# A change to a kernel

A Trainium2 kernel in raw Bass. Each change is traced through the code before it is run; then its result is given, and at the end why.

## The inputs

The reference program's inputs, by name, type and shape:

~~~text
x: float32 [64, 32, 512]
itok_B_0_15: int32 [64]
itok_B_6_15: int32 [64]
itok_Bx16_0_63: int32 [64, 16]
itok_B_207_1644: int32 [64]
L0_cond_weights: float32 [16, 32, 32]
L1_cond_base_weight: float32 [512, 512]
L1_cond_base_bias: float32 [512]
L1_cond_lora_A_w: float32 [32, 16, 512]
L1_cond_lora_B_w: float32 [32, 512, 16]
L2_cond_Wq: float32 [4096, 512]
L2_cond_Wk: float32 [1024, 512]
L2_cond_Wv: float32 [1024, 512]
L2_cond_Wo: float32 [512, 4096]
L2_cond_q_norm_w: float32 [128]
L2_cond_k_norm_w: float32 [128]
L2_cond_k_cache: float32 [64, 32, 8, 128]
L2_cond_v_cache: float32 [64, 32, 8, 128]
L3_cond_weights: float32 [16, 32, 32]
~~~

## The kernel

This version passes the check below. Parts that the changes do not touch are left out, as marked.

~~~python
from contextlib import ExitStack
import concourse.bass as bass
import numpy as np
from concourse import mybir
F32 = mybir.dt.float32
F32R = mybir.dt.float32r
I32 = mybir.dt.int32
ALU = mybir.AluOpType
ACT = mybir.ActivationFunctionType
B, C, T = 64, 32, 512
D, HQ, HK = 128, 32, 8
REP = HQ // HK
PAGES, PSIZE, NPP = 64, 32, 16
L = NPP * PSIZE
RANK, LORAS = 16, 32
CONDS = 16
P = 128
BT = P // C
NT = B // BT
HC = T // P
KW = (NPP + 1) * PSIZE
# ... lines 22 to 24 left out
UG = BT * HK
NU = B * HK
SPLIT_AT = 5
SPLIT_LAG = 4
FIRST_AT = {8: 0, 13: 1}
# ... lines 30 to 36 stand in the diff
NEG = -1e30
TWO_PI = 2.0 * np.pi
C1 = 6.28125
C2 = float(np.float32(1.93500518798828125e-3))
C3 = float(np.float32(TWO_PI - 6.28125 - 1.93500518798828125e-3))
ROUND = 1.5 * 2.0 ** 23
PI_IN = float(np.nextafter(np.float32(np.pi), np.float32(0)))
def ge(eng, sem, val):
    if not isinstance(val, int) or val > 0:
        eng.wait_ge(sem, val)
def build(nc, x, cond_row, id_row, bt_row, idx_pages, seq_tok, seq_all, w0, w3, wb, bias,
          lora_a, lora_b, wqk, wv, wo, qn, kn, kT_cache, v_cache, ident_c, iota_c, row_c, invf_c,
          hmask_c, out):
    ctx = ExitStack()
    with ctx:
        def sb(name, shape, dt=F32):
            return ctx.enter_context(nc.sbuf_tensor(name, shape, dt))
        def rounded(name, region_at, offset, n):
            return nc.alloc_sbuf_tensor_at(name, [P, n], F32R, offset=region_at + 4 * offset)
        def sem(name):
            return ctx.enter_context(nc.semaphore(name))
        qkT_d = nc.dram_tensor("qkT_d", (B, D, QKB, P), F32, kind="Internal").ap()
        v_d = nc.dram_tensor("v_d", (REP, NT * P, VB, D), F32, kind="Internal").ap()
        oT_d = nc.dram_tensor("oT_d", (NT, D, BT, T), F32, kind="Internal").ap()
        x2_d = nc.dram_tensor("x2_d", (NT, P, T), F32, kind="Internal").ap()
        atA = -(-nc.sbuf_base // 32) * 32
        regA = sb("regA", [P, HQ * T])
        x2T_hi, x2T_lo = (rounded(f"x2T_{part}", atA, i * HC * NT * P, HC * NT * P)[:, :].rearrange("p (c n) -> p c n", c=HC)
                          for i, part in enumerate(("hi", "lo")))
        WSZ = H2 * T
        wo_hi, wo_lo = (rounded(f"wo_{part}", atA, i * WSZ, WSZ)[:, :] for i, part in enumerate(("hi", "lo")))
        wo_raw = regA[:, WSZ:2 * WSZ]
        KSZ, VSZ, OSZ = (NPP + 1) * HK * PSIZE, 4 * HK * D, VB * D
        KV = KSZ + VSZ + OSZ
        atK = -(-nc.sbuf_base // 32) * 32
        regK = sb("regK", [P, 2 * KV])
        k_sb = [regK[:, i * KV:i * KV + KSZ].rearrange("p (s h t) -> p s h t", s=NPP + 1, h=HK) for i in range(2)]
# ... lines 74 to 77 left out
        o3_raw = [regK[:, KV + i * H2 * P:KV + (i + 1) * H2 * P] for i in range(2)]
        o3_parts = [rounded(f"o3_{part}", atK, KV + (2 + i) * H2 * P, H2 * P)[:, :] for i, part in enumerate(("hi", "lo"))]
        tabs = regK[:, KV:KV + 4 * NT * D].rearrange("p (k t d) -> p k t d", k=4, t=NT)
        at = [0]
        def inK(n):
            at[0] += n
            assert at[0] <= 2 * KV
            return regK[:, at[0] - n:at[0]]
        x2_sb = [inK(T) for _ in range(4)]
        wb_lo = rounded("wb_lo", atK, at[0], HC * T)[:, :]
        wb_sb = inK(HC * T)
        x_sb = [inK(T) for _ in range(4)]
        x1_sb = [inK(T) for _ in range(4)]
        x1T_sb = [inK(T) for _ in range(4)]
        bd0 = [inK(P) for _ in range(4)]
        a4 = [inK(BT * HC * RANK).rearrange("p (c n) -> p c n", c=HC) for _ in range(4)]
        b4 = [inK(T) for _ in range(4)]
        hT = [inK(P) for _ in range(4)]
# ... lines 96 to 102 stand in the diff
        def inC(n):
            at[0] += n
            assert at[0] <= CSZ
            return regC[:, at[0] - n:at[0]]
        def parts(name, n):
            at[0] += n
            assert at[0] <= CSZ
            return rounded(name, atC, at[0] - n, n)[:, :]
        w_hi = [parts(f"w_hi{i}", HC * T) for i in range(2)]
        w_raw = [regC[:, at[0] + i * HC * T:at[0] + (i + 1) * HC * T] for i in range(2)]
        w_lo = [parts(f"w_lo{i}", HC * T) for i in range(2)]
        t12 = [inC(T) for _ in range(4)]
# ... lines 115 to 118 left out
        qr_sb = [inC(T) for _ in range(4)]
        x1T_hi, x1T_lo = ([rounded(f"x1T_{part}{i}", atC, at[0] - 2 * T + (2 * k + i) * T, T)[:, :] for i in range(2)]
                          for k, part in enumerate(("hi", "lo")))
        st_sb = [inC(T) for _ in range(2)]
        sq_sb = inC(T)
        qn_sb = qr_sb[0].rearrange("p (k d) -> p k d", k=4)[:, 0:2, :]
        hmask = qr_sb[0][0:BT * RANK, 2 * P:3 * P]
        invf, seqi = qr_sb[0][:, 3 * P:3 * P + D // 2], qr_sb[0][:, 3 * P + D // 2:4 * P].bitcast(I32)
# ... lines 127 to 136 stand in the diff
        k_hi.append(parts("k_hi1", KW))
# ... lines 138 to 155 stand in the diff
        seqt = sb("seqt", [P, NT], I32)
        pos = sb("pos", [P, NT])
        seqf = sb("seqf", [P, B])
        HD = D // 2
        ang, turns, red = (regK[:, KV + (i + 4) * NT * HD:KV + (i + 5) * NT * HD] for i in range(3))
# ... lines 161 to 168 stand in the diff
        rstd = sb("rstd", [P, 4, 4])
        epsc = sb("epsc", [P, 1])
        nmx = sb("nmx", [P, 4])
        rs = sb("rs", [P, 4])
        rinv = sb("rinv", [P, 4])
        warm = sb("warm", [P, 2])
        hold = sb("hold", [P, 4])
        S = ctx.enter_context(nc.psum_tensor("S", [P, 1024], F32))
        oP = ctx.enter_context(nc.psum_tensor("oP", [P, 2048], F32))
        bank2 = [ctx.enter_context(nc.psum_tensor(f"bank{i}", [P, 512], F32)) for i in range(6, 8)]
        bank = [S[:, 0:512], S[:, 512:1024]] + [oP[:, i * 512:(i + 1) * 512] for i in range(4)] + [b[:, :] for b in bank2]
        pT, yP = bank[6], bank[7]
        S0 = 512 - 9 * PSIZE
        scores = S[:, S0:S0 + KW]
        o_heads = oP[:, :].rearrange("p (j q r s) -> p j q r s", j=4, q=4, s=C)[:, :, 0, :, :]
# ... lines 184 to 214 left out
        s_mask, s_qk, s_mx, s_exp, s_ri, s_p = (sem(f"s_{x}") for x in ("mask", "qk", "mx", "exp", "ri", "p"))
        s_ta, s_tb, s_evA, s_evB = sem("s_ta"), sem("s_tb"), sem("s_evA"), sem("s_evB")
        s_pv, s_po = sem("s_pv"), sem("s_po")
        s_ohi, s_oev, s_ost, s_ostst = sem("s_ohi"), sem("s_oev"), sem("s_ost"), sem("s_ostst")
        s_wo, s_x2r, s_x2y, s_x2yst = sem("s_wo"), sem("s_x2r"), sem("s_x2y"), sem("s_x2yst")
        s_o3 = [sem(f"s_o3{i}") for i in range(2)]
# ... lines 221 to 232 stand in the diff
            for dst, src in ((cond[:], cond_row), (ids, id_row)):
                sp.dma_start(dst, src).then_inc(s_ids, 16)
            sp.dma_start(w0_sb, w0).then_inc(s_w0, 16)
            def load_x(i, j):
                i, j, t = tile(i, j)
                sp.dma_start(x_sb[j], x[bass.ds(t, 1)].rearrange("a p n -> p (a n)")).then_inc(s_xin[j], 16)
            def load_b(i, j):
                i, j, t = tile(i, j)
                _, rows = nc.values_load_multi_w_load_instructions(
                    ids[0:1, bass.ds(t * BT, BT)], engines=SP, min_val=0, max_val=LORAS - 1)
                for b in range(BT):
                    sp.dma_start(b4[j][b * RANK:(b + 1) * RANK, :],
                                 lora_b[bass.ds(rows[b], 1)].rearrange("a r n -> r (a n)")).then_inc(s_bin[j], 16)
# ... lines 246 to 265 left out
            with sp.Fori(2, NT // 4) as i:
                for j in range(4):
                    sp.wait_ge(s_x1, i * 4 - 3 + j)
                    load_x(i, j)
# ... lines 270 to 276 stand in the diff
                for t in range(NT):
                    sp.wait_ge(s_vc, j * NT + t + 1)
                    sp.dma_start(v_d[:, t * P:(t + 1) * P, j, :].rearrange("r p d -> p r d"),
                                 st_sb[t % 2].rearrange("p (r d) -> p r d", r=REP)).then_inc(s_vst[t % 2], 16)
# ... lines 281 to 289 stand in the diff
            def load_own_k(b, par):
                sp.dma_start(k_sb[par][:, NPP, :, :].rearrange("p h t -> p (h t)"),
                             qkT_d[bass.ds(b, 1), :, HK:QKB, :].rearrange("a p e n -> p (a e n)")).then_inc(s_k[par], 16)
            def load_q(b, par):
                sp.dma_start(q_sb[par][:, :],
                             qkT_d[bass.ds(b, 1), :, 0:HK, :].rearrange("a p e n -> p (a e n)")).then_inc(s_q[par], 16)
            def load_own_v(b, par):
                for r in range(REP):
                    sp.dma_start(vo_sb[par][r * C:(r + 1) * C, :],
                                 v_d[r, bass.ds(b * C, C), :, :].rearrange("p j d -> p (j d)")).then_inc(s_vs[par], 16)
# ... lines 300 to 306 stand in the diff
                             st_sb[t % 2].rearrange("p (b n) -> p b n", b=BT)).then_inc(s_qst[t % 2], 16)
            with sp.Fori(0, (QKB - 2) // 2) as ee:
                for k in range(2):
                    e = ee * 2 + k
                    for t in range(NT):
                        store_qk(e, t)
                        if t == NT - LAG:
                            sp.dma_start(w_raw[k],
                                         wqk[bass.ds(e + 2, 1)].rearrange("a p c n -> p (a c n)")).then_inc(s_w, 16)
            for t in range(NT):
                store_qk(QKB - 2, t)
            for t in range(NT):
                store_qk(QKB - 1, t)
                if t == 2:
                    for j in range(2):
                        sp.wait_ge(s_vst[j], 16 * VB * NT // 2)
                    sp.wait_ge(s_qst[0], 16 * ((QKB - 1) * NT // 2 + 1))
                    load_own_k(0, 0)
# ... lines 325 to 338 stand in the diff
                        sp.wait_ge(s_qp, g * (2 * BT) + 2 * (k + 1))
# ... lines 340 to 346 stand in the diff
                    sp.dma_start(oT_d[bass.ds(g, 1), :, k, :].rearrange("a p n -> p (a n)"), o_st).then_inc(s_ostst, 16)
                    if last and k == 2:
                        sp.wait_ge(s_klo, NU - HK)
# ... lines 350 to 369 stand in the diff
                sp.dma_start(xy[i], x2_d[bass.ds(g, 1)].rearrange("a p n -> p (a n)")).then_inc(s_xy[i], 16)
            def store_out(g, i):
                sp.wait_ge(s_out, g + 1)
                sp.dma_start(out[bass.ds(g, 1)].rearrange("a p n -> p (a n)"), xy[i]).then_inc(s_outst, 16)
# ... lines 374 to 381 stand in the diff
            sp.wait_ge(s_o3lo, 1)
            load_o(2, 0)
# ... lines 384 to 390 left out
            with sp.Fori(0, NT // 2 - 2) as gg:
                for i in range(2):
                    turn_over(gg * 2 + i, i, True)
# ... lines 394 to 399 left out
        def _(pool):
# ... lines 401 to 403 left out
            def pick(i, j):
                ge(pool, s_hmm, i * 4 - 3 + j)
                _, rows = nc.values_load_multi_w_load_instructions(
                    ids[0:1, bass.ds(i * 16 + 4 * j, BT)], engines=PL, min_val=0, max_val=LORAS - 1)
                for b in range(BT):
                    nc.gpsimd.tensor_copy(a4[j][:, :, b * RANK:(b + 1) * RANK],
                                          la_sb[:, bass.ds(rows[b], 1), :].rearrange("p a (c r) -> p (a c) r", c=HC))\
# ... lines 411 to 413 left out
            with pool.Fori(1, NT // 4) as i:
# ... lines 415 to 419 left out
            def next_idx(b, k):
                nc.gpsimd.tensor_copy(idx[k][:], idx_all[:, bass.ds(b * 4, 4)]).then_inc(s_idx, 1)
            def gather_v(k, par, m):
                nc.gpsimd.indirect_dma_start(
                    out=v_sb[par][:, m, :], out_offset=None, in_=v_cache,
                    in_offset=bass.IndirectOffsetOnAxis(ap=idx[k][:, m:m + 1], axis=0)).then_inc(s_v[par], 16)
# ... lines 426 to 432 left out
            def add_halves(e, t):
# ... lines 434 to 436 left out
                for lo, hi in ((0, HD), (HD, 0)):
                    nc.gpsimd.tensor_tensor(qv[:, :, lo:lo + HD], t1_sb[t % 2][:, :, lo:lo + HD],
                                            t2_sb[t % 2][:, :, hi:hi + HD], ALU.add).then_inc(s_qr, 1)
# ... lines 440 to 444 left out
            def step(g, u):
                fixed = isinstance(g, int)
                k, m = (u - 10) // HK, (u - 10) % HK
                if m < 4 and not (fixed and not 2 <= g * BT + k + 2 < B):
                    if m == 0:
                        b = g * BT + (k + 2)
                        pool.wait_ge(s_idx, b + 1)
                        pool.wait_ge(s_po, g * (2 * BT) + 2 * (k + 1))
                        next_idx(b + 1, (k + 3) % 4)
                    gather_v((k + 2) % 4, k % 2, m)
# ... lines 455 to 467 left out
            pool.wait_ge(s_po, NU // 4)
# ... lines 469 to 471 left out
        def _(act):
            def pick(dst, table, tile, done):
                _, cs = nc.values_load_multi_w_load_instructions(
                    cond[0:1, bass.ds(tile * BT, BT)], engines=[mybir.EngineType.Activation], min_val=0, max_val=CONDS - 1)
                for b in range(BT):
                    at = slice(b * C, (b + 1) * C)
                    nc.scalar.copy(dst[at, at], table[at, bass.ds(cs[b], 1), :].rearrange("p a d -> p (a d)")).then_inc(done, 1)
            def x1_turned(i, j):
                i, j, t = tile(i, j)
                act.wait_ge(s_tx1, t + 1)
                nc.scalar.copy(x1T_sb[j], bank[4]).then_inc(s_x1T, 1)
                act.wait_ge(s_x1T, t + 1)
                nc.scalar.copy(x1T_hi[j % 2], x1T_sb[j]).then_inc(s_x1hi, 1)
# ... lines 485 to 487 left out
            def x2_turned(i, j):
# ... lines 489 to 492 left out
                act.dma_start(x2_d[bass.ds(t, 1)].rearrange("a p n -> p (a n)"), x2_sb[j]).then_inc(s_x2st[j], 16)
            def split_w(block, k, c):
                if c == 0:
                    act.wait_ge(s_w, 16 * block + 16)
                at = slice(c * T, (c + 1) * T)
                nc.scalar.copy(w_hi[k][:, at], w_raw[k][:, at]).then_inc(s_whi, 1)
# ... lines 499 to 520 left out
            for c in range(HC):
                nc.scalar.copy(wb_hi[:, c * T:(c + 1) * T], wb_sb[:, c * T:(c + 1) * T]).then_inc(s_wbhi, 1)
# ... lines 523 to 527 left out
            for j in range(VB):
                for t in range(NT):
# ... lines 530 to 532 left out
                    nc.scalar.copy(st_sb[t % 2], bank[t % 4]).then_inc(s_vc, 1)
# ... lines 534 to 539 left out
            def squares(e, t):
# ... lines 541 to 546 left out
                nc.scalar.activation(sd[:, t % 4, :], ss[:, t % 4, :], ACT.Sqrt, bias=epsc[:], scale=1.0 / D).then_inc(s_sd, 1)
            def evac(e, t):
                act.wait_ge(s_tq, e * NT + t + 1)
                ge(act, s_qst[t % 2], e * 128 + 16 * (t // 2))
                nc.scalar.copy(st_sb[t % 2].rearrange("p (b h s) -> p h b s", b=BT, h=4),
# ... lines 552 to 566 left out
            with act.Fori(0, QKB // 2 - 1) as ee:
                block_qk(ee * 2 + 1, 1)
                block_qk(ee * 2 + 2, 0)
            def split_k(n, u, pair):
# ... lines 571 to 573 left out
                ge(act, s_qk, n - 1)
                nc.scalar.copy(k_hi[u % 2].rearrange("p (s t) -> p s t", t=PSIZE), k_sb[b][:, :, h, :]).then_inc(s_khi, 1)
            def split_q(m, u, pair):
                b, h = u // HK % 2, u % HK
                if h == 0:
                    act.wait_ge(s_q[b], pair * 16 + 16)
                ge(act, s_qk, m * 4 - 4)
                nc.scalar.copy(q_hi[u // 4 % 2], q_sb[b][:, h * P:h * P + HW]).then_inc(s_qhi, 1)
            def exps(n, u):
                act.wait_ge(s_mx, n + 1)
# ... lines 584 to 598 stand in the diff
            def own_turned(g, u):
                act.wait_ge(s_tb, g * HK + u // 4)
                ge(act, s_po, g * HK + (u // 4 - 1))
                nc.scalar.copy(pTo_sb, pT[:, 0:P]).then_inc(s_evB, 1)
            def split_wo(half, h, raw):
                if h == 0:
# ... lines 605 to 611 stand in the diff
                    own_turned(g, u)
                if not (fixed and n + 1 >= NU):
                    exps(n + 1, u + 1)
                if not (fixed and n + 4 >= NU):
                    split_k(n + 4, u + 4, g * 2 + (u + 4) // (2 * HK))
                act.wait_ge(s_ta, n + 1)
# ... lines 618 to 626 stand in the diff
                if t in FIRST_AT:
                    if FIRST_AT[t] == 0:
                        split_q(0, 0, 0)
# ... lines 630 to 634 left out
                    split_k(2, 2, 0)
                evac(QKB - 1, t)
# ... lines 637 to 654 stand in the diff
                nc.scalar.copy(o3_hi[i].rearrange("p (r b s) -> p b r s", b=BT, s=C),
                               o3_raw[i].rearrange("p (b r s) -> p b r s", b=BT, s=C)).then_inc(s_o3hi, 1)
                ge(act, s_l3, g - 1)
# ... lines 658 to 663 stand in the diff
                split_wo(1, h, wo3_raw)
            high(1, 1)
            with act.Fori(1, NT // 2) as gg:
                for i in range(2):
                    high(gg * 2 + i, i)
        @block.vector
        def _(dve):
# ... lines 671 to 683 left out
            def own_rank(i, j):
                i, j, t = tile(i, j)
                dve.wait_ge(s_hmm, t + 1)
                nc.vector.tensor_tensor(hT[j][0:BT * RANK, :], bank[5][0:BT * RANK, 0:P], hmask, ALU.mult).then_inc(s_hT, 1)
            def add1(i, j):
                i, j, t = tile(i, j)
                dve.wait_ge(s_mm1, t + 1)
                ge(dve, s_x2st[j], i * 16)
                nc.vector.tensor_tensor(x2_sb[j], bank[2 + j % 2], x1_sb[j], ALU.add).then_inc(s_x2, 1)
            def x2_low(i, j):
                i, j, t = tile(i, j)
                at = bass.ds(t * P, P)
                dve.wait_ge(s_x2T, t + 1)
                nc.vector.tensor_tensor(x2T_lo[:, :, at], bank[6 + j % 2].rearrange("p (c n) -> p c n", c=HC),
                                        x2T_hi[:, :, at].bitcast(F32), ALU.subtract).then_inc(s_x2lo, 1)
            def split_w(block, k, c):
                dve.wait_ge(s_whi, block * HC + (c + 1))
                at = slice(c * T, (c + 1) * T)
# ... lines 702 to 707 left out
            def round1a(i, first, last):
                for j in range(4):
# ... lines 710 to 714 left out
                    if not (first and j == 0):
# ... lines 716 to 723 left out
            for c in range(HC):
                dve.wait_ge(s_wbhi, c + 1)
                at = slice(c * T, (c + 1) * T)
                nc.vector.tensor_tensor(wb_lo[:, at], wb_sb[:, at], wb_hi[:, at].bitcast(F32), ALU.subtract).then_inc(s_wblo, 1)
            dve.wait_ge(s_const, 32)
            round1a(0, True, False)
            with dve.Fori(1, NT // 4 - 1) as i:
# ... lines 731 to 733 left out
            dve.wait_ge(s_late, LATE)
# ... lines 735 to 737 left out
            link(nc.vector.tensor_tensor(a3, pos[:, :].unsqueeze(2).to_broadcast([P, NT, HD]),
                                         invf[:, :].unsqueeze(1).to_broadcast([P, NT, HD]), ALU.mult))
            for k, turn in ((0, 0.0), (1, 0.25)):
                link(nc.vector.tensor_scalar(red, ang, 1.0 / TWO_PI, turn, ALU.mult, ALU.add))
                link(nc.vector.tensor_scalar(turns, red, ROUND, None, ALU.add))
                link(nc.vector.tensor_scalar(turns, turns, ROUND, None, ALU.subtract))
                link(nc.vector.scalar_tensor_tensor(out=red, in0=turns, scalar=-C1, in1=ang, op0=ALU.mult, op1=ALU.add))
                link(nc.vector.scalar_tensor_tensor(out=red, in0=turns, scalar=-C2, in1=red, op0=ALU.mult, op1=ALU.add))
                link(nc.vector.scalar_tensor_tensor(out=red, in0=turns, scalar=-C3, in1=red, op0=ALU.mult, op1=ALU.add))
                link(nc.vector.tensor_scalar(red, red, turn * TWO_PI, PI_IN, ALU.add, ALU.min))
                nc.vector.tensor_scalar(trig[k], red, -PI_IN, None, ALU.max).then_inc(s_ang, 1)
# ... lines 749 to 756 stand in the diff
            dve.wait_ge(s_sin, 2)
            sin3, cos3 = (trig[k].rearrange("p (t f) -> p t f", t=NT) for k in range(2))
            for k in range(2):
                for half, sign in ((0, 1.0), (HD, -1.0)):
                    w = qn_sb[:, k, half:half + HD].unsqueeze(1).to_broadcast([P, NT, HD])
                    nc.vector.tensor_tensor(tabs[:, 2 * k, :, half:half + HD], cos3, w, ALU.mult)
                    last = nc.vector.scalar_tensor_tensor(out=tabs[:, 2 * k + 1, :, half:half + HD], in0=sin3, scalar=sign,
                                                          in1=w, op0=ALU.mult, op1=ALU.mult)
            link(last)
            nc.vector.memset(epsc[:], EPS).then_inc(s_tab, 1)
            def rotate(e, t, k):
# ... lines 768 to 770 left out
                ge(dve, s_qr, n * 2 - 2)
                dve.wait_ge(s_rstd, n + 1)
                for m, dst in ((0, t1_sb), (1, t2_sb)):
                    for h in range(4):
                        last = nc.vector.scalar_tensor_tensor(
                            out=dst[t % 2][:, h, :], in0=bank[t % 4][:, h * D:(h + 1) * D], scalar=rstd[:, t % 4, h:h + 1],
                            in1=tabs[:, 2 * k + m, t, :], op0=ALU.mult, op1=ALU.mult)
                last.then_inc(s_rot, 1)
            def block_qk(e, buf, table):
# ... lines 780 to 792 stand in the diff
                dve.wait_ge(s_khi, n + 1)
                lo, hi = (k[u % 2].rearrange("p (s t) -> p s t", t=PSIZE) for k in (k_lo, k_hi))
                nc.vector.tensor_tensor(lo, k_sb[b][:, :, h, :], hi.bitcast(F32), ALU.subtract).then_inc(s_klo, 1)
            def split_q(m, u):
                b, h, i = u // HK % 2, u % HK, u // 4 % 2
                dve.wait_ge(s_qhi, m + 1)
                nc.vector.tensor_tensor(q_lo[i], q_sb[b][:, h * P:h * P + HW], q_hi[i].bitcast(F32), ALU.subtract)\
                    .then_inc(s_qp, 1)
            def masked_max(n, u, b):
                if u % HK == 0:
                    dve.wait_ge(s_mask, b + 1)
# ... lines 804 to 810 stand in the diff
                nc.vector.reciprocal(rinv[:, u % 4:u % 4 + 1], rs[:, u % 4:u % 4 + 1]).then_inc(s_ri, 1)
            def normalise(n, u):
                dve.wait_ge(s_ri, n + 1)
# ... lines 814 to 833 stand in the diff
                    split_k(n + 3, u + 3)
                if not (fixed and n + 2 >= NU):
                    masked_max(n + 2, u + 2, g * BT + (u + 2) // HK)
# ... lines 837 to 849 stand in the diff
                block_qk(ee * 2 + 1, 1, 0)
# ... lines 851 to 856 left out
            split_k(2, 2)
# ... lines 858 to 877 stand in the diff
                                        o3_raw[i].rearrange("p (b r s) -> p b r s", b=BT, s=C),
                                        o3_hi[i].rearrange("p (r b s) -> p b r s", b=BT, s=C).bitcast(F32), ALU.subtract)\
# ... lines 880 to 889 left out
            for h in range(H2):
# ... lines 891 to 893 left out
            with dve.Fori(0, NT // 2 - 1) as gg:
                for i in range(2):
                    low(gg * 2 + (i + 2), i)
                    residual3(gg * 2 + (i + 1), 1 - i)
                    finish(gg * 2 + i, i)
# ... lines 899 to 902 left out
        def _(pe):
# ... lines 904 to 1010 left out
            def turn_p(g, u):
                n = g * UG + u
                pe.wait_ge(s_p, n + 1)
                if u % 4:
                    ge(pe, s_evA, n)
                else:
                    ge(pe, s_evB, g * HK + u // 4)
                transposes(pT, p_sb[u % 4]).then_inc(s_ta, 1)
            def turn_own(g, u):
                pe.wait_ge(s_evA, g * UG + u + 1)
                nc.tensor.transpose(pT[:, 0:P], po_sb[u // 4 % 2], ident[:]).then_inc(s_tb, 1)
            def values(g, u):
                n = g * UG + u
                b, j = u // HK % 2, u % 4
                if u % HK == 0:
                    pair = g * 2 + u // (2 * HK)
                    pe.wait_ge(s_v[b], pair * 64 + 64)
                    ge(pe, s_ost, g * BT + u // HK)
# ... lines 1029 to 1031 left out
                for m in range(4):
                    last = nc.tensor.matmul(oP[:, j * 512:j * 512 + P], v_sb[b][:, m, u % HK * D:(u % HK + 1) * D],
                                            pT_sb[u % 2][:, m * P:(m + 1) * P], start=(m == 0), stop=False)
                last.then_inc(s_pv, 1)
                if j == 3:
# ... lines 1037 to 1039 left out
                    at = u // 4 % 2 * D
                    for r in range(4):
                        rows = slice(r * C, (r + 1) * C)
                        last = nc.tensor.matmul(oP[:, r * 512:r * 512 + P], vo_sb[b][rows, at:at + D], pTo_sb[rows, :],
                                                start=False, stop=True)
                    last.then_inc(s_po, 1)
            def split_product(dst, o, w, h, first, last):
                rows, cols = slice(h * P, (h + 1) * P), slice(h * T, (h + 1) * T)
# ... lines 1048 to 1070 stand in the diff
                    values(g - 1, UG - 1)
                if u % 4 == 3:
                    turn_own(g, u)
# ... lines 1074 to 1077 left out
            with pe.Fori(0, QKB // 2 - 1) as ee:
                block_qk(ee * 2 + 1, 1, False)
                block_qk(ee * 2 + 2, 0, False)
            block_qk(QKB - 1, 1, True)
# ... lines 1082 to 1097 stand in the diff
                for h in range(H2):
                    if first:
                        pe.wait_ge(s_wolo, H2 + h + 1)
                    last = split_product(bank[i], (o3_hi[i], o3_lo[i]), (wo_hi, wo3_lo), h, h == 0, h == H2 - 1)
# ... lines 1102 to 1109 left out
            with pe.Fori(1, NT // 2) as gg:
                for i in range(2):
                    out_proj3(gg * 2 + i, i, False)
                    mix3(gg * 2 + (i - 1), 1 - i)
            mix3(NT - 1, 1)
def kernel(x, itok_B_0_15, itok_B_6_15, itok_Bx16_0_63, itok_B_207_1644, L0_cond_weights, L1_cond_base_weight,
# ... lines 1116 to 1119 left out
    def blocks(w, n):
        return np.asarray(w).reshape(n, T, HC, P).transpose(0, 3, 2, 1)
    bt = np.asarray(itok_Bx16_0_63)
    seq = np.asarray(itok_B_207_1644)
    of_row = np.arange(P) // C
    lora_a = np.asarray(L1_cond_lora_A_w).reshape(LORAS, RANK, HC, P).transpose(3, 0, 2, 1).reshape(P, LORAS, HC * RANK)
    arrays = {
# ... lines 1127 to 1133 stand in the diff
        "w0": np.tile(np.asarray(L0_cond_weights).transpose(1, 0, 2), (BT, 1, 1)),
        "w3": np.tile(np.asarray(L3_cond_weights).transpose(1, 0, 2), (BT, 1, 1)),
        "wb": np.asarray(L1_cond_base_weight).reshape(T, HC, P).transpose(2, 1, 0),
        "bias": np.asarray(L1_cond_base_bias).reshape(1, T),
        "lora_a": lora_a,
        "lora_b": np.asarray(L1_cond_lora_B_w).transpose(0, 2, 1),
        "wqk": np.concatenate([blocks(L2_cond_Wq, HK), blocks(L2_cond_Wk, HK // 4)]),
        "wv": blocks(L2_cond_Wv, VB),
        "wo": np.asarray(L2_cond_Wo).reshape(T, 2, H2, D).transpose(1, 3, 2, 0).reshape(2, D, H2 * T),
        "qn": np.repeat(np.asarray(L2_cond_q_norm_w).reshape(1, D), P, axis=0),
        "kn": np.repeat(np.asarray(L2_cond_k_norm_w).reshape(1, D), P, axis=0),
        "kT_cache": np.asarray(L2_cond_k_cache).transpose(0, 3, 2, 1).reshape(PAGES, D, HK * PSIZE),
        "v_cache": np.asarray(L2_cond_v_cache).reshape(PAGES * PSIZE, HK * D),
        "ident_c": np.eye(P, dtype=np.float32),
        "iota_c": np.tile(np.arange(L, dtype=np.float32), (P, 1)),
        "row_c": (np.arange(P) % C).astype(np.float32).reshape(P, 1),
        "invf_c": np.tile((1.0 / 10000.0 ** (np.arange(0, D, 2) / D)).astype(np.float32), (P, 1)),
        "hmask_c": np.repeat(np.repeat(np.eye(BT, dtype=np.float32), RANK, axis=0), C, axis=1),
    }
    arrays = {k: np.ascontiguousarray(v) for k, v in arrays.items()}
# ... lines 1154 to 1158 left out
    return np.asarray(r.results[0]["out"]).reshape(B, C, T)
~~~

## The check

Each version is built for the chip and then run in the instruction-level simulator with its race detector on. The run must end, and the outputs must be finite and agree with the reference within bounds. A version can fail by a data race, a semaphore race, a deadlock, NaN or inf, wrong values, a read of memory that it has not written, or a refusal by the build. The simulator fills memory that was never written with NaN and refuses most reads of bytes that still belong to an earlier tile. The race detector takes semaphore waits and drains, with what follows from them, as order. Queue order serves between TensorE's matmuls and transposes, except in the row-tile case below; on another engine it does not order a compute instruction's write after an earlier compute instruction's read, whatever the distance. It also counts as data races, when nothing orders them, two engines on one PSUM bank and 32-partition quadrant, reads included; two matmuls from different row tiles of one tiling mode into one bank and quadrant; and two Pool instructions in which different Q7 cores both read or both write the same 16 partitions, the cores being counted from each operand's start partition. A wait on an engine's compute instruction covers its earlier compute instructions. Most reads of SBUF or PSUM bytes last written under another tensor's name are refused, padding included.

## Change 1, to the kernel above

~~~diff
--- before.py
+++ after.py
@@ -30,7 +30,13 @@
 LAG = 3
 ROT = 24
 H2 = HQ // 2
-WO_AT = {UG - 2: 0, UG - 1: 2, 0: 4, 1: 6, 2: 8, 3: 11, 4: 14, 5: H2}
+SLOTS = 6
+WO_AT = {u: 3 if u in (1, 5, 9, 13) else 2 for u in (UG - 2, UG - 1, *range(20))}
+WO_FROM, at = {}, 0
+for u in WO_AT:
+    WO_FROM[u], at = at, at + WO_AT[u]
+assert at == 3 * H2
+WO_END = 21
 WO_SPLIT = 8
 SCALE = 1.0 / float(np.sqrt(D))
 EPS = 1e-6
@@ -96,7 +102,7 @@
         w0_sb = inK(CONDS * C).rearrange("p (k d) -> p k d", k=CONDS)
         la_sb = inK(LORAS * HC * RANK).rearrange("p (k n) -> p k n", k=LORAS)
         ids = inK(B)[0:1, :].bitcast(I32)
-        CSZ = 30 * T + 224
+        CSZ = 17120
         atC = -(-nc.sbuf_base // 32) * 32
         regC = sb("regC", [P, CSZ])
         at[0] = 0
@@ -127,10 +133,14 @@
         idxi = qr_sb[1][:, 0:B * 4].bitcast(I32)
         at[0] = 0
         q_sb = [inC(HK * P) for _ in range(2)]
-        oT_hi = parts("oT_hi", H2 * P)
+        w3_sb = q_sb[0][:, 0:CONDS * C].rearrange("p (k d) -> p k d", k=CONDS)
+        o_st = inC(T)
+        x2r = inC(T)
+        pT_sb = [inC(L) for _ in range(2)]
         q_hi, q_lo = [parts("q_hi0", HW)], [parts("q_lo0", HW)]
         k_hi = [parts("k_hi0", KW)]
         po_sb = [inC(P) for _ in range(2)]
+        pTo_sb = inC(P)
         assert at[0] <= 12 * T
         at[0] = 12 * T
         k_lo = [None, parts("k_lo1", KW)]
@@ -138,18 +148,14 @@
         q_hi.append(parts("q_hi1", HW))
         q_lo.append(parts("q_lo1", HW))
         p_next = [inC(KW) for _ in range(3)]
-        pT_sb = [inC(L) for _ in range(2)]
-        pTo_sb = inC(P)
-        o_st = inC(T)
-        x2r = inC(T)
-        oT_lo = parts("oT_lo", H2 * P)
-        assert at[0] <= CSZ - 2 * KW
-        at[0] = CSZ - 2 * KW
+        oT_hi, oT_lo = (parts(f"oT_{part}", SLOTS * H2 * C) for part in ("hi", "lo"))
+        assert at[0] >= 27 * T
         p_sb = [inC(KW)] + p_next
         k_lo[0] = parts("k_lo0", KW)
-        o3_hi, o3_lo = ((y, x) for x, y in zip((oT_hi, oT_lo), o3_parts))
+        assert at[0] == CSZ
+        o3_hi, o3_lo = ((y, x[:, 0:H2 * P]) for x, y in zip((oT_hi, oT_lo), o3_parts))
         xy = [o_st, x2r]
-        mask = [sb(f"mask{i}", [P, KW]) for i in range(2)]
+        mask = sb("mask", [P, KW])
         ident = sb("ident", [P, P])
         iota = sb("iota", [P, L])
         rowc = sb("rowc", [P, 1])
@@ -161,8 +167,8 @@
         idx_all = sb("idx_all", [P, (B + 1) * 4], I32)
         idx = [sb(f"idx{i}", [P, 4], I32) for i in range(4)]
         cond = sb("cond", [1, B], I32)
-        btab = sb("btab", [1, B * NPP], I32)
-        w3_sb = sb("w3_sb", [P, CONDS, C])
+        btab = sb("btab", [1, 2, BT * NPP], I32)
+        btab0 = sb("btab0", [1, 2 * NPP], I32)
         bd3 = [pT_sb[i][:, 0:P] for i in range(2)]
         ss = sb("ss", [P, 4, 4])
         sd = sb("sd", [P, 4, 4])
@@ -221,12 +227,16 @@
         s_xy = [sem(f"s_xy{i}") for i in range(2)]
         s_o3hi, s_o3lo, s_wo3, s_x3 = sem("s_o3hi"), sem("s_o3lo"), sem("s_wo3"), sem("s_x3")
         s_bd3 = [sem(f"s_bd3{i}") for i in range(2)]
+        s_w3 = sem("s_w3")
         s_l3, s_out, s_outst = sem("s_l3"), sem("s_out"), sem("s_outst")
         LATE = 16 * 10
         KLOAD = 16 * (NPP + 1)
         block = ctx.enter_context(nc.Block())
         def tile(i, j):
             return i + j // 4, j % 4, i * 4 + j
+        def slot_of(o, par, b):
+            k = 4 + b if par and b < 2 else b
+            return o.rearrange("p (j r n) -> p j r n", j=4, n=SLOTS * C)[:, :, :, k * C:(k + 1) * C]
         @block.sync
         def _(sp):
             SP = [mybir.EngineType.SP]
@@ -270,7 +280,7 @@
                     sp.wait_ge(s_mm1, i * 4 - 3 + j)
                     load_b(i, j)
             for dst, src in ((seqt[:], seq_tok), (invf, invf_c), (rowc[:], row_c), (qn_sb[:, 0, :], qn), (qn_sb[:, 1, :], kn),
-                             (btab[:], bt_row), (iota[:], iota_c), (seqi, seq_all), (idxi, idx_pages), (w3_sb[:], w3)):
+                             (btab0[:], bt_row[:, 0:2 * NPP]), (btab[:, 0, :], bt_row[:, 2 * NPP:(2 + BT) * NPP]), (iota[:], iota_c), (seqi, seq_all), (idxi, idx_pages)):
                 sp.dma_start(dst, src).then_inc(s_late, 16)
             sp.wait_ge(s_late, LATE)
             for j in range(VB):
@@ -281,9 +291,11 @@
                 sp.wait_ge(s_vp, (j + 1) * NT)
                 sp.wait_ge(s_w, 16 * (2 + j))
                 sp.dma_start(w_raw[j], wqk[j].rearrange("p c n -> p (c n)")).then_inc(s_w, 16)
-            def load_pages(b, par, first=0, count=NPP):
-                _, pages = nc.values_load_multi_w_load_instructions(
-                    btab[0:1, bass.ds(b * NPP + first, count)], engines=SP, min_val=0, max_val=PAGES - 1)
+            def load_table(g, par, count):
+                sp.dma_start(btab[0:1, par, 0:count],
+                             bt_row[0:1, bass.ds(g * (BT * NPP) + 2 * NPP, count)]).then_inc(s_x2yst, 16)
+            def load_pages(table, par, first=0, count=NPP):
+                _, pages = nc.values_load_multi_w_load_instructions(table, engines=SP, min_val=0, max_val=PAGES - 1)
                 for n in range(count):
                     sp.dma_start(k_sb[par][:, first + n, :, :].rearrange("p h t -> p (h t)"),
                                  kT_cache[bass.ds(pages[n], 1)].rearrange("a p n -> p (a n)")).then_inc(s_k[par], 16)
@@ -300,7 +312,7 @@
             sp.wait_ge(s_x2T, NT)
             for j in range(4):
                 sp.wait_ge(s_x2st[j], 16 * (NT // 4))
-            load_pages(0, 0)
+            load_pages(btab0[0:1, 0:NPP], 0)
             def store_qk(e, t):
                 sp.wait_ge(s_qT, e * NT + t + 1)
                 sp.dma_start(qkT_d[t * BT:(t + 1) * BT, :, bass.ds(e, 1), :].rearrange("b p a n -> p b (a n)"),
@@ -325,14 +337,24 @@
                     load_q(0, 0)
                     load_own_v(0, 0)
                 if 4 <= t < 12:
-                    load_pages(1, 1, (t - 4) * 2, 2)
+                    load_pages(btab0[0:1, NPP + (t - 4) * 2:NPP + (t - 3) * 2], 1, (t - 4) * 2, 2)
             load_own_k(1, 1)
             load_q(1, 1)
             load_own_v(1, 1)
             for j in range(2):
                 sp.wait_ge(s_qst[j], 16 * QKB * NT // 2)
             sp.dma_start(wo_raw, wo[0]).then_inc(s_wo_in, 16)
-            def group(g, first, last):
+            def rows_of(g, par):
+                for i in range(2):
+                    a = (1 - i if par else i) * 2 * C
+                    yield x2r[i * 2 * C:(i + 1) * 2 * C, :], x2_d[bass.ds(g, 1), a:a + 2 * C].rearrange("a p n -> p (a n)")
+            def load_rows(g, par):
+                for here, there in rows_of(g, par):
+                    sp.dma_start(here, there).then_inc(s_x2r, 16)
+            def store_rows(g, par):
+                for here, there in rows_of(g, par):
+                    sp.dma_start(there, here).then_inc(s_x2yst, 16)
+            def group(g, par, first, last):
                 for k in range(BT):
                     b = g * BT + (k + 2)
                     if not (last and k >= 2):
@@ -340,7 +362,7 @@
                         load_q(b, k % 2)
                         sp.wait_ge(s_klo, g * UG + HK * (k + 1))
                         load_own_k(b, k % 2)
-                        load_pages(b, k % 2)
+                        load_pages(btab[0:1, par, k * NPP:(k + 1) * NPP], k % 2)
                         sp.wait_ge(s_po, g * (2 * BT) + 2 * (k + 1))
                         load_own_v(b, k % 2)
                     sp.wait_ge(s_ost, g * BT + (k + 1))
@@ -350,20 +372,24 @@
                         sp.wait_ge(s_qp, (NU - HK) // 4)
                         sp.wait_ge(s_po, NU // 4 - 2)
                         sp.dma_start(wo3_raw, wo[1]).then_inc(s_wo_in, 16)
-                    if k == 0 and not first:
+                    if k == 2 and not first:
                         sp.wait_ge(s_x2y, g)
-                        sp.dma_start(x2_d[bass.ds(g - 1, 1)].rearrange("a p n -> p (a n)"), x2r).then_inc(s_x2yst, 16)
-                    if k == 1:
-                        ge(sp, s_x2yst, g * 16)
-                        sp.dma_start(x2r, x2_d[bass.ds(g, 1)].rearrange("a p n -> p (a n)")).then_inc(s_x2r, 16)
-            group(0, True, False)
-            with sp.Fori(1, NT - 1) as g:
-                group(g, False, False)
-            group(NT - 1, False, True)
+                        store_rows(g - 1, 1 - par)
+                    if k == 2 and not last:
+                        load_table(g + 1, 1 - par, BT * NPP)
+                    if k == 3:
+                        sp.wait_ge(s_x2yst, g * 48 if last else g * 48 + 16)
+                        load_rows(g, par)
+            group(0, 0, True, False)
+            with sp.Fori(0, NT // 2 - 1) as gg:
+                group(gg * 2 + 1, 1, False, False)
+                group(gg * 2 + 2, 0, False, False)
+            group(NT - 1, 1, False, True)
             sp.wait_ge(s_klo, NU)
             sp.wait_ge(s_qp, NU // 4)
             sp.wait_ge(s_po, NU // 4)
             sp.wait_ge(s_ostst, 16 * 3 * BT)
+            sp.dma_start(w3_sb, w3).then_inc(s_w3, 16)
             def load_o(g, i):
                 sp.dma_start(o3_raw[i], oT_d[bass.ds(g, 1)].rearrange("a p b n -> p (a b n)")).then_inc(s_o3[i], 16)
             def load_xy(g, i):
@@ -374,8 +400,8 @@
             for i in range(2):
                 load_o(i, i)
             sp.wait_ge(s_x2y, NT)
-            sp.dma_start(x2_d[NT - 1], x2r).then_inc(s_x2yst, 16)
-            sp.wait_ge(s_x2yst, 16 * NT)
+            store_rows(NT - 1, 1)
+            sp.wait_ge(s_x2yst, 48 * NT - 16)
             for i in range(2):
                 load_xy(i, i)
             sp.wait_ge(s_ostst, 16 * B)
@@ -584,15 +610,14 @@
                 p = p_sb[u % 4]
                 nc.scalar.activation(p, p, ACT.Exp, bias=nmx[:, u % 4:u % 4 + 1],
                                      scale=-1.0, accum_out=rs[:, u % 4:u % 4 + 1]).then_inc(s_exp, 1)
-            def out_heads(g, u):
+            def out_heads(g, u, par):
                 q = (u - 4) // 4
                 act.wait_ge(s_po, g * HK + (q + 1))
                 if q % 2 == 0:
-                    if q == 0:
+                    b = q // 2
+                    if b == 2:
                         ge(act, s_wo, g)
-                    b = q // 2
-                    nc.scalar.copy(oT_hi.rearrange("p (j r n) -> p j r n", j=4, n=P)[:, :, :, b * C:(b + 1) * C],
-                                   o_heads).then_inc(s_ohi, 1)
+                    nc.scalar.copy(slot_of(oT_hi, par, b), o_heads).then_inc(s_ohi, 1)
                 else:
                     ge(act, s_ostst, g * (16 * BT) + 16 * (q // 2))
                     nc.scalar.copy(o_st.rearrange("p (j r s) -> p j r s", j=4, s=C), o_heads).then_inc(s_ost, 1)
@@ -605,7 +630,7 @@
                     act.wait_ge(s_wo_in, 16 * half + 16)
                 at = slice(h * T, (h + 1) * T)
                 nc.scalar.copy(wo_hi[:, at], raw[:, at]).then_inc(s_wohi, 1)
-            def step(g, u):
+            def step(g, u, par):
                 n = g * UG + u
                 fixed = isinstance(n, int)
                 if u % 4 == 0 and not (fixed and n == 0):
@@ -618,9 +643,9 @@
                 ge(act, s_pv, n - 1)
                 nc.scalar.copy(pT_sb[u % 2], pT).then_inc(s_evA, 1)
                 if u % 4 == 0 and not (fixed and n == 0):
-                    out_heads(g, u)
-                if u % 4 == 3 and not (fixed and n + 5 >= NU):
-                    split_q(g * (UG // 4) + (u // 4 + 2), u + 5, g * 2 + (u + 5) // (2 * HK))
+                    out_heads(g, u, par)
+                if u % 4 == 2 and not (fixed and n + 6 >= NU):
+                    split_q(g * (UG // 4) + (u // 4 + 2), u + 6, g * 2 + (u + 6) // (2 * HK))
             for t in range(NT):
                 if t + LAG < NT:
                     squares(QKB - 1, t + LAG)
@@ -637,18 +662,22 @@
             split_k(3, 3, 0)
             split_q(1, 4, 0)
             for u in range(ROT):
-                step(0, u)
+                step(0, u, 0)
                 if 0 <= u - WO_SPLIT < H2:
                     split_wo(0, u - WO_SPLIT, wo_raw)
-            with act.Fori(0, NT - 1) as g:
+            def group(g, par):
                 for u in range(ROT, UG):
-                    step(g, u)
+                    step(g, u, par)
                 for u in range(ROT):
-                    step(g + 1, u)
+                    step(g + 1, u, 1 - par)
+            with act.Fori(0, NT // 2 - 1) as gg:
+                group(gg * 2, 0)
+                group(gg * 2 + 1, 1)
+            group(NT - 2, 0)
             for u in range(ROT, UG):
-                step(NT - 1, u)
+                step(NT - 1, u, 1)
             own_turned(NT - 1, UG)
-            out_heads(NT - 1, UG)
+            out_heads(NT - 1, UG, 1)
             def high(g, i):
                 act.wait_ge(s_o3[i], (g - i) * 8 + 16)
                 ge(act, s_wo3, g - 1)
@@ -658,6 +687,7 @@
                 pick(bd3[i], w3_sb, g, s_bd3[i])
             act.wait_ge(s_late, LATE)
             act.wait_ge(s_zero3, 2)
+            act.wait_ge(s_w3, 16)
             high(0, 0)
             act.wait_ge(s_wo, NT)
             for h in range(H2):
@@ -749,8 +779,7 @@
                 dve.wait_ge(s_ang, k + 1)
             for c in range(HC):
                 split_w(VB, 0, c)
-            for i in range(2):
-                nc.vector.memset(mask[i][:, L:KW], 0.0)
+            nc.vector.memset(mask[:, L:KW], 0.0)
             nc.vector.tensor_copy(seqf[:], seqi)
             nc.vector.memset(idx_all[:, B * 4:], 0.0)
             nc.vector.tensor_scalar(idx_all[:, 0:B * 4], idxi, float(PSIZE), rowc[:], ALU.mult, ALU.add).then_inc(s_idx0, 1)
@@ -780,13 +809,13 @@
                 for t in range(NT):
                     rotate(e, t, table)
                     if buf is None and t == NT - 4:
-                        make_mask(0, 0)
+                        make_mask(0)
                         split_q(0, 0)
                         split_k(0, 0)
                     if 0 <= t - SPLIT_AT - SPLIT_LAG < HC and buf is not None:
                         split_w(e + (VB + 1), 1 - buf, t - SPLIT_AT - SPLIT_LAG)
-            def make_mask(b, par):
-                nc.vector.tensor_scalar(mask[par][:, 0:L], iota[:], seqf[:, bass.ds(b, 1)], NEG, ALU.is_ge, ALU.mult)\
+            def make_mask(b):
+                nc.vector.tensor_scalar(mask[:, 0:L], iota[:], seqf[:, bass.ds(b, 1)], NEG, ALU.is_ge, ALU.mult)\
                     .then_inc(s_mask, 1)
             def split_k(n, u):
                 b, h = u // HK % 2, u % HK
@@ -804,7 +833,7 @@
                 dve.wait_ge(s_qk, n + 1)
                 nc.vector.memset(hold[:, u % 4:u % 4 + 1], 0.0)
                 nc.vector.tensor_tensor_reduce(
-                    out=p_sb[u % 4], in0=scores, in1=mask[u // HK % 2][:], scale=-SCALE, scalar=3e38,
+                    out=p_sb[u % 4], in0=scores, in1=mask[:], scale=-SCALE, scalar=3e38,
                     op0=ALU.add, op1=ALU.min, accum_out=nmx[:, u % 4:u % 4 + 1]).then_inc(s_mx, 1)
             def inverse(n, u):
                 dve.wait_ge(s_exp, n + 1)
@@ -814,20 +843,19 @@
                 p, j = p_sb[u % 4], u % 4
                 nc.vector.tensor_scalar(po_sb[u // 4 % 2][:, j * C:(j + 1) * C], p[:, L:KW], rinv[:, j:j + 1], None, ALU.mult)
                 nc.vector.tensor_scalar(p[:, 0:L], p[:, 0:L], rinv[:, j:j + 1], None, ALU.mult).then_inc(s_p, 1)
-            def out_low(g, b):
+            def out_low(g, b, par):
                 dve.wait_ge(s_ohi, g * BT + (b + 1))
-                at = slice(b * C, (b + 1) * C)
-                lo, hi = (o.rearrange("p (j r n) -> p j r n", j=4, n=P)[:, :, :, at] for o in (oT_lo, oT_hi))
+                lo, hi = (slot_of(o, par, b) for o in (oT_lo, oT_hi))
                 nc.vector.tensor_tensor(lo, o_heads, hi.bitcast(F32), ALU.subtract).then_inc(s_oev, 1)
             def residual(g):
                 dve.wait_ge(s_wo, g + 1)
-                dve.wait_ge(s_x2r, g * 16 + 16)
+                dve.wait_ge(s_x2r, g * 32 + 32)
                 nc.vector.tensor_tensor(x2r, yP, x2r, ALU.add).then_inc(s_x2y, 1)
             def split_wo(half, h, lo, raw):
                 dve.wait_ge(s_wohi, half * H2 + h + 1)
                 at = slice(h * T, (h + 1) * T)
                 nc.vector.tensor_tensor(lo[:, at], raw[:, at], wo_hi[:, at].bitcast(F32), ALU.subtract).then_inc(s_wolo, 1)
-            def step(g, u, before):
+            def step(g, u, before, par):
                 n = g * UG + u
                 fixed = isinstance(n, int)
                 if not (fixed and n + 3 >= NU):
@@ -837,13 +865,13 @@
                 if not (fixed and n + 1 >= NU):
                     inverse(n + 1, u + 1)
                     normalise(n + 1, u + 1)
-                if u % HK == 3 and not (fixed and n + HK >= NU):
-                    make_mask(g * BT + (u // HK + 1), (u // HK + 1) % 2)
-                if u % 4 == 1 and not (fixed and n + 3 >= NU):
-                    split_q(g * (UG // 4) + (u // 4 + 1), u + 3)
+                if u % HK == 5 and not (fixed and n + 3 >= NU):
+                    make_mask(g * BT + (u // HK + 1))
+                if u % 4 == 3 and not (fixed and n + 5 >= NU):
+                    split_q(g * (UG // 4) + (u // 4 + 2), u + 5)
                 if u % HK == 4:
-                    out_low(g, u // HK)
-                if before is not None and u == 6:
+                    out_low(g, u // HK, par)
+                if before is not None and u == WO_END:
                     residual(before)
             block_qk(0, 0, 0)
             with dve.Fori(0, HK // 2 - 1) as ee:
@@ -858,20 +886,25 @@
             masked_max(1, 1, 0)
             inverse(0, 0)
             normalise(0, 0)
+            split_q(1, 4)
             for u in range(ROT):
                 if u == 4:
                     for j in range(2):
                         dve.wait_ge(s_qst[j], 16 * QKB * NT // 2)
-                step(0, u, None)
+                step(0, u, None, 0)
                 if 0 <= u - WO_SPLIT < H2:
                     split_wo(0, u - WO_SPLIT, wo_lo, wo_raw)
-            with dve.Fori(0, NT - 1) as g:
+            def group(g, par):
                 for u in range(ROT, UG):
-                    step(g, u, None)
+                    step(g, u, None, par)
                 for u in range(ROT):
-                    step(g + 1, u, g)
+                    step(g + 1, u, g, 1 - par)
+            with dve.Fori(0, NT // 2 - 1) as gg:
+                group(gg * 2, 0)
+                group(gg * 2 + 1, 1)
+            group(NT - 2, 0)
             for u in range(ROT, UG):
-                step(NT - 1, u, None)
+                step(NT - 1, u, None, 1)
             def low(g, i):
                 dve.wait_ge(s_o3hi, g + 1)
                 nc.vector.tensor_tensor(o3_lo[i].rearrange("p (r b s) -> p b r s", b=BT, s=C),
@@ -1048,23 +1081,26 @@
                 for m, (a, c) in enumerate(((0, 0), (0, 1), (1, 0))):
                     done = nc.tensor.matmul(dst, o[a][:, rows], w[c][:, cols], start=(first and m == 0), stop=(last and m == 2))
                 return done
-            def out_proj(g, h0, h1):
-                if h0 == 0:
+            def out_proj(g, par, first, count):
+                if first == 0:
                     pe.wait_ge(s_oev, g * BT + BT)
                     pe.wait_ge(s_wolo, H2)
-                for h in range(h0, h1):
-                    last = split_product(yP, (oT_hi, oT_lo), (wo_hi, wo_lo), h, h == 0, h == H2 - 1)
-                if h1 == H2:
+                for i in range(first, first + count):
+                    h, (a, w) = i // 3, ((oT_hi, wo_hi), (oT_hi, wo_lo), (oT_lo, wo_hi))[i % 3]
+                    at = (h * SLOTS + (2 if par else 0)) * C
+                    last = nc.tensor.matmul(yP, a[:, at:at + P], w[:, h * T:(h + 1) * T],
+                                            start=(i == 0), stop=(i == 3 * H2 - 1))
+                if first + count == 3 * H2:
                     last.then_inc(s_wo, 1)
-            def step(g, u, before):
+            def step(g, u, before, par):
                 n = g * UG + u
                 fixed = isinstance(n, int)
                 if not (fixed and n + 2 >= NU):
                     score(n + 2, u + 2, g * (UG // 4) + (u + 2) // 4)
                 turn_p(g, u)
                 of = g if u >= UG - 2 else before
-                if u in WO_AT and WO_AT[u] < H2 and of is not None:
-                    out_proj(of, WO_AT[u], WO_AT[(u + 1) % UG])
+                if u in WO_AT and of is not None:
+                    out_proj(of, par if of is g else 1 - par, WO_FROM[u], WO_AT[u])
                 if u > 0:
                     values(g, u - 1)
                 elif not (fixed and n == 0):
@@ -1082,16 +1118,20 @@
             score(1, 1, 0)
             pe.wait_ge(s_qT, QKB * NT)
             for u in range(ROT):
-                step(0, u, None)
-            with pe.Fori(0, NT - 1) as g:
+                step(0, u, None, 0)
+            def group(g, par):
                 for u in range(ROT, UG):
-                    step(g, u, None)
+                    step(g, u, None, par)
                 for u in range(ROT):
-                    step(g + 1, u, g)
+                    step(g + 1, u, g, 1 - par)
+            with pe.Fori(0, NT // 2 - 1) as gg:
+                group(gg * 2, 0)
+                group(gg * 2 + 1, 1)
+            group(NT - 2, 0)
             for u in range(ROT, UG):
-                step(NT - 1, u, None)
+                step(NT - 1, u, None, 1)
             values(NT - 1, UG - 1)
-            out_proj(NT - 1, WO_AT[0], H2)
+            out_proj(NT - 1, 1, WO_FROM[0], 3 * H2 - WO_FROM[0])
             def out_proj3(g, i, first):
                 pe.wait_ge(s_o3lo, g + 1)
                 ge(pe, s_x3, g - 1)
@@ -1127,7 +1167,7 @@
         "x": np.asarray(x).reshape(NT, P, T),
         "cond_row": np.asarray(itok_B_0_15).reshape(1, B),
         "id_row": np.asarray(itok_B_6_15).reshape(1, B),
-        "bt_row": bt.reshape(1, B * NPP),
+        "bt_row": np.concatenate([bt.reshape(1, B * NPP), bt.reshape(1, B * NPP)[:, 0:2 * NPP]], axis=1),
         "idx_pages": np.repeat(bt.reshape(B, 4, 4).transpose(2, 0, 1).reshape(4, B * 4), PSIZE, axis=0),
         "seq_tok": seq.reshape(NT, BT)[:, of_row].T,
         "seq_all": np.repeat(seq.reshape(1, B), P, axis=0),
~~~

### Trace

1. The diff in order.
   - `WO_AT`, `WO_FROM`, `WO_END`: output projection cut into 48 matmuls spread over steps.
   - `CSZ = 17120`; `w3_sb` laid over `q_sb[0]`; `o_st`, `x2r`, `pT_sb`, `pTo_sb` moved low in regC; `oT_hi`, `oT_lo` become six-slot buffers high in regC.
   - One `mask`; `btab` holds two tables, plus `btab0`; new `s_w3` and `slot_of`.
   - SP: `load_table`, `rows_of`, `load_rows`, `store_rows`, new `s_x2yst` counts, two-group loop.
   - ACT: `out_heads` writes slots, waits `s_wo` only at b == 2; `split_q` one step earlier.
   - DVE: `make_mask` at u%8 == 5, `split_q` at u%4 == 3, residual at u = 21.
   - PE: `out_proj` by pieces. Host: `bt_row` gets 32 extra entries.

2. Layout of regC. `split_q` takes a slice of width `HW` at heads 0 and 4 only, four heads per call. With HW = 4·128 = 512, the low part is 2048+512+512+1024+1024+544+256+128 = 6048, within 6144. From 6144: 544+544+512+512+1632 gives 9888. `oT_hi` is 6·16·32 = 3072, so 9888..12960; `oT_lo` is 12960..16032; `p_sb[0]` and `k_lo0` end at 17120. Both asserts hold. Independently of HW, the equality assert puts `oT_hi` at 17120−1088−6144 = 9888.

3. SBUF total: regC grows 1536 words (6144 B). One mask leaves (2176 B), `w3_sb` (2048 B), `btab` shrinks by 896 words (3584 B), `btab0` adds 128 B. The net is smaller by 1536 B, so space closes.

4. `s_x2yst`: group 0 adds 16 and awaits 16. Group 1 adds 32+16, total 64, and awaits 48+16. Group 15 adds 32, total 720 = 48·15. The final store brings 752 = 48·16−16. Each wait is for the full sum issued, so no partial count can meet it.

5. Tables. Group g uses b = 4g+k+2, offset 64g+32+16k, matching `load_table`. For g = 15 the range ends at 1056, which the two appended rows supply. Can the load at k == 2 overwrite a table SP still reads? Its last reader issued page loads for b = 4g+1; SP has awaited `s_klo` ≥ 32g+16, which follows those pages' arrival and split. Ordered.

6. Single mask. At u = 5, `masked_max(7)` reads it and `make_mask` rewrites it on the same engine. Between them `inverse(6)` increments `s_ri` and `normalise(6)` waits for 7. That increment comes after `masked_max(7)` on DVE, so the wait covers it.

7. `split_q`: ACT u = 2 does m = 2 after `s_qk` ≥ 4, with DVE following at u = 3; the preamble adds m = 1. SP's `load_q(2)` needs `s_qp` ≥ 2, already met. No cycle appears here.

8. Output slots. Even groups use slots 0..3; odd groups put b 0,1 in 4,5 and b 2,3 in 2,3, read from slot 2. Rows come out as b2,b3,b0,b1, and `rows_of` swaps the two 64-row halves to match. `WO_AT` sums 22·2+4 = 48, ending at u = 19. ACT waits `s_wo` at b == 2 (u = 20), before slots 2,3 are rewritten; b 0,1 two groups later follow that wait. Closed.

9. `w3_sb` is loaded after `s_qp` = NU/4 and read after `s_w3` ≥ 16. `x2r`, `o_st`, `pT_sb` at 2048..4096 replace `w_hi1`; ACT's `s_ta` wait on PE covers the last projection matmuls. Closed.

10. What lay under the new `oT_hi`? The earlier regC layout is w_hi 8T, w_lo 8T, t12 4T, qr 4T, st 2T, sq T, ending at 27T, which is the assert's own number. So `st_sb[0]` is 12288..12800 and `st_sb[1]` 12800..13312. `oT_hi` reaches 12960. With `slot_of` at par 0, b 0, head h goes to 9888+192h, 32 wide: h = 13 gives 12384, h = 14 gives 12576, h = 15 gives 12768..12800. All three lie inside `st_sb[0]`.

11. Who still reads `st_sb[0]`? The SP DMA in `store_qk(QKB - 1, 14)` reads all of it and increments `s_qst[0]`. The ACT writer is `out_heads(0, 4, 0)`. Its own waits are `s_po` ≥ 1 and, for b == 2 only, `s_wo`. The last `evac` calls wait `e * 128 + 16 * (t // 2)`: t = 14 awaits 112 within the block, which covers the store of t = 12, not that of t = 14.

12. Does another path cover it? DVE waits the full `s_qst` at u == 4, before its `step(0, 4)`. At step 4 ACT needs, among others, `s_mx` ≥ 6, `s_qk` ≥ 7, `s_ta` ≥ 5 and `s_po` ≥ 1. `masked_max(5)`, `split_k(6)` and `normalise(4)` all belong to DVE step 3, before that wait. SP awaits full `s_qst` only before the `wo_raw` load, and ACT first waits `s_wo_in` in `split_wo` at u = 8, after the u = 4 write. The own-k, q and v loads of b 0 are issued at t == 2, after only the store of t = 0 is awaited; those of b 1 are issued after the last store, without a wait on it. The Trainium skill says DMAs on one queue are not ordered in completion, so a `s_k[1]` wait proves nothing about the store.

13. Before the change the st area held `oT_lo`, written by DVE under its u == 4 wait, while `oT_hi` sat at 2048. Now ACT writes there with no such wait. The b 1 slot, at u = 12, comes after `s_wo_in` and is safe. Some lines of ACT's `split_k` and preamble, and of Pool and PE, are left out; no printed line orders the pair.

14. Forecast: counts, slots, tables and space close. The one fault met is ACT's first `oT_hi` write over `st_sb[0]` against the last even store's DMA read. It is unordered on every schedule by the printed waits, whatever the timing, so the race detector should report a data race.

Verdict before the run: it fails with a data race (chance of passing: 12 in 100).

### Result

The version passed the check. It also gave the right result on a Trainium2 chip.

## Why change 1 passed

A near version failed with a semaphore race:

~~~text
SemaphoreRace: SP (I-1785) waits for semaphore $214 s_bt >= 16, which can be met by SP (I-1782) (incremented it to 16) and also by SP (I-1783) (incremented it to 32): on hardware the wait may pass after either.
~~~

From that version to this one (the hunks that bear on the fault; 2 others are left out):

~~~diff
--- before.py
+++ after.py
@@ -281,5 +281,5 @@
                     load_b(i, j)
             for dst, src in ((seqt[:], seq_tok), (invf, invf_c), (rowc[:], row_c), (qn_sb[:, 0, :], qn), (qn_sb[:, 1, :], kn),
-                             (btab0[:], bt_row[:, 0:2 * NPP]), (iota[:], iota_c), (seqi, seq_all), (idxi, idx_pages)):
+                             (btab0[:], bt_row[:, 0:2 * NPP]), (btab[:, 0, :], bt_row[:, 2 * NPP:(2 + BT) * NPP]), (iota[:], iota_c), (seqi, seq_all), (idxi, idx_pages)):
                 sp.dma_start(dst, src).then_inc(s_late, 16)
             sp.wait_ge(s_late, LATE)
@@ -294,5 +294,5 @@
             def load_table(g, par, count):
                 sp.dma_start(btab[0:1, par, 0:count],
-                             bt_row[0:1, bass.ds(g * (BT * NPP) + 2 * NPP, count)]).then_inc(s_bt, 16)
+                             bt_row[0:1, bass.ds(g * (BT * NPP) + 2 * NPP, count)]).then_inc(s_x2yst, 16)
             def load_pages(table, par, first=0, count=NPP):
                 _, pages = nc.values_load_multi_w_load_instructions(table, engines=SP, min_val=0, max_val=PAGES - 1)
@@ -356,7 +356,4 @@
                     sp.dma_start(there, here).then_inc(s_x2yst, 16)
             def group(g, par, first, last):
-                if not last:
-                    load_table(g + 1, 1 - par, BT * NPP)
-                sp.wait_ge(s_bt, g * 16 + 16)
                 for k in range(BT):
                     b = g * BT + (k + 2)
@@ -379,8 +376,9 @@
                         sp.wait_ge(s_x2y, g)
                         store_rows(g - 1, 1 - par)
+                    if k == 2 and not last:
+                        load_table(g + 1, 1 - par, BT * NPP)
                     if k == 3:
-                        ge(sp, s_x2yst, g * 32)
+                        sp.wait_ge(s_x2yst, g * 48 if last else g * 48 + 16)
                         load_rows(g, par)
-            load_table(0, 0, BT * NPP)
             group(0, 0, True, False)
             with sp.Fori(0, NT // 2 - 1) as gg:
~~~

The place that the trace doubted was the reuse of `st_sb[0]`. `out_heads(0, 4, 0)` on ACT writes `oT_hi` over bytes that the last even store reads. The order comes two ACT steps earlier: at u = 2, `split_q(g * (UG // 4) + (u // 4 + 2), u + 6, ...)` is `split_q(2, 8, 0)`, with b = 1 and h = 0, so `act.wait_ge(s_q[b], pair * 16 + 16)` waits for `load_q(1, 1)`. SP issues that load after every `store_qk(QKB - 1, t)`. By the Trainium skill's DMA page, each increment lands after every earlier write of its SDMA engine; both transfers span 128 partitions, hence 16 engines.

The near version broke on the tables. `load_table(0, 0, BT * NPP)` and group 0's `load_table(g + 1, ...)` both raised `s_bt` before the wait for 16; the message names increments to 16 and to 32. Here the first table counts in `s_late`, awaited in full. Later ones go out at `k == 2` into `s_x2yst`, and `k == 3` awaits exactly the sum issued: 16, 64, and 720 at the last group.

The trace in hindsight. Step 12 is wrong. It lists some of the waits of ACT's step 4 but not those ACT had already passed, and says "a `s_k[1]` wait proves nothing about the store". Step 7 had noted that "ACT u = 2 does m = 2" without asking which other semaphore that call awaits. With u + 6 = 8 it is head 0 of b = 1, so the printed wait on `s_q[1]` stands before the write. The skill's warning was also misread: a later transfer on few engines proves little about an earlier one on 16, but a full count from 16 engines covers earlier writes on all of them. Steps 13 and 14 repeat the error in "no printed line orders the pair" and "unordered on every schedule"; that ACT has no `s_qst` wait of its own there is true, but the wait on `s_q[1]` serves. The addresses in step 10 recount correctly, and step 4's counts are right and close the near version's fault.

To carry over. When a buffer is moved over a staging area that a DMA store still reads, list every wait the new writer's engine has passed since that store was issued, in earlier steps too, and check whether one is the full count of a later DMA from the same issuer over the same SDMA engines. When transfers share a semaphore, check that each wait equals all increments issued so far, or that each increment it leaves out is ordered after the wait or after the increments it counts.
